# Two conditioned layers: gated scan, fast-weight attention and mixture-of-experts routing

A Trainium2 kernel in raw Bass, and a series of changes to it. Each change is traced through the code, then its result is given.

The kernel runs twelve phases, and each engine ends a phase in `finish`, where it drains, adds 1 to `phase_end` and waits for five increments per phase. Inside a phase, five hand-written queues run hardware loops (`Fori`) whose waits compute their thresholds from the loop index, so semaphores count upward through the whole program. Starting credits such as `pe.sem_inc(x_turned, 2)` let the first passes over double-buffered tiles go through. For the expert layers, `pool` copies row numbers into `idx_st` and gathers token rows by indirect DMA, `pe` transposes and multiplies into the four two-bank tensors `ps`, and `dve` adds biases. For the attention of the second layer, 4 × 8 steps update the weights `w_in` and `w_out`, which are set afresh for every `bp`.

## The inputs

The reference program's inputs, by name, type and shape:

~~~text
L0_attn_u: float32 [8, 512, 128]
L0_attn_dt: float32 [64]
L0_attn_A: float32 [64]
L0_attn_Bmat: float32 [128, 64]
L0_attn_C: float32 [64, 128]
L0_attn_D: float32 [128]
L0_attn_norm_w: float32 [128]
L0_ffn_w_red: float32 [128, 16]
L0_ffn_wg: float32 [8, 16]
L0_ffn_W1: float32 [8, 128, 256]
L0_ffn_b1: float32 [8, 256]
L0_ffn_W2: float32 [8, 256, 128]
L0_ffn_b2: float32 [8, 128]
L0_c: float32 [8, 128]
L0_wmod: float32 [128, 768]
L1_attn_Wq: float32 [1024, 128]
L1_attn_Wk: float32 [1024, 128]
L1_attn_Wv: float32 [1024, 128]
L1_attn_Wlr: float32 [32, 128]
L1_attn_Wbeta: float32 [32, 128]
L1_attn_Wo: float32 [128, 1024]
L1_attn_W_in_init: float32 [1, 64, 16, 64]
L1_attn_W_out_init: float32 [1, 64, 16, 64]
L1_ffn_Wg: float32 [128, 8]
L1_ffn_W1: float32 [8, 128, 512]
L1_ffn_b1: float32 [8, 512]
L1_ffn_W2: float32 [8, 512, 128]
L1_ffn_b2: float32 [8, 128]
L1_c: float32 [8, 128]
L1_wmod: float32 [128, 768]
~~~

## The kernel

This version passes the check below. Parts that the changes do not touch are left out, as marked.

~~~python
from contextlib import ExitStack
import concourse.bass as bass
from concourse import mybir
ALU = mybir.AluOpType
ACT = mybir.ActivationFunctionType
AX_X = mybir.AxisListType.X
F32 = mybir.dt.float32
BF16 = mybir.dt.bfloat16
I32 = mybir.dt.int32
ds = bass.ds
P = 128
B, L, C = 8, 512, 128
BP = B // 2
CH = 64
NC = L // CH
T = BP * NC
W8 = NC * C
S = 64
G = 16
E = 8
F0 = 256
F1 = 512
CAP = 256
H, D = 16, 64
HP = H // 2
HD = H * D
TILES0 = T + E
GRP = 4
SLOTS1 = E * CAP
LN_EPS, RMS_EPS = 1e-5, 1e-6
BASE_LR, BASE_WD = 0.001, 0.9
SA, CA, GA, SB, CB, GB = range(6)
class Chain:
    def __init__(self, eng, sem):
        self.eng, self.sem, self.base, self.k = eng, sem, 0, 0
    def link(self, ins):
        ins.then_inc(self.sem, 1)
        self.k += 1
        self.eng.wait_ge(self.sem, self.base + self.k)
    def enter(self, i, per):
        self.outer, self.per = self.base + self.k, per
        self.base, self.k = self.outer + i * per, 0
    def leave(self, n):
        assert self.k == self.per, (self.k, self.per)
        self.base, self.k = self.outer + n * self.per, 0
def program(nc, A):
    ctx = ExitStack()
    with ctx:
        def sb(name, shape, dt=F32):
            return ctx.enter_context(nc.sbuf_tensor(name, shape, dt))
        def sem(name):
            return ctx.enter_context(nc.semaphore(name))
# ... lines 53 to 69 left out
        def view(at, n, dt=F32):
            v = arena[:, at:at + n]
            return v if dt is F32 else v.bitcast(dt)
# ... lines 73 to 76 left out
        ps = [ctx.enter_context(nc.psum_tensor(f"ps{i}", [P, 1024], F32)) for i in range(4)]
# ... lines 78 to 137 left out
        h_dram = [nc.dram_tensor(f"h_rows{f}", (B * L, C), F32, kind="Internal").ap() for f in range(2)]
        o_dram = [nc.dram_tensor(f"o_rows{f}", (n, C), F32, kind="Internal").ap() for f, n in enumerate((TILES0 * P, SLOTS1))]
# ... lines 140 to 147 left out
        zs = view(5120, 2048)
        prob = view(7168, 2048)
        p_tok, pa, g_tok = view(9216, 1024), view(10240, 1024), view(11264, 1024)
        oT = view(12288, 1024)
        th = [view(13312 + 1024 * u, 1024) for u in range(2)]
        w_dec = view(15360, 4096)
        w_in, w_out, w_outT = view(19456, 2048), view(21504, 2048), view(23552, 2048)
        wd = view(25600, 1024)
        lr = view(26624, 1024)
        y_gated = small[:, 128:256]
        z_max, z_sum, z_rec = small[:, 256:288], small[:, 288:320], small[:, 320:352]
        s_sum = small[:, 352:368]
        phase_end, passed = sem("phase_end"), sem("passed")
        x_in, c_in, wm_in, a0_in = sem("x_in"), sem("c_in"), sem("wm_in"), sem("a0_in")
        dve_step2 = sem("dve_step2")
        consts_made, dve_step, act_step, pool_step = sem("consts_made"), sem("dve_step"), sem("act_step"), sem("pool_step")
        cond_tanh, cond_spread = sem("cond_tanh"), sem("cond_spread")
        mod_mm, mod_out = sem("mod_mm"), sem("mod_out")
        ln_centered, ln_squared, ln_var, ln_std, ln_scaled = (sem("ln_" + n) for n in ("centered", "squared", "var", "std", "scaled"))
        h_ready, h_turned, hT_ready, hT_used = (sem(n) for n in ("h_ready", "h_turned", "hT_ready", "hT_used"))
        a0_exp, a0_par, a0_sq, a0_up, a0_rms, a0_scan, a0_y, a0_gated, a0_yg_used = (
            sem("a0_" + n) for n in ("exp", "par", "sq", "up", "rms", "scan", "y", "gated", "yg_used"))
        a1_w, sel_made, wlb_in = sem("a1_w"), sem("sel_made"), sem("wlb_in")
        rt_mm, rt_tanh, rt_sum, rt_spread, rt_wd, rt_lr, rt_cred = (sem("rt_" + n) for n in ("mm", "tanh", "sum", "spread", "wd", "lr", "cred"))
        pe_z, pe_a, pe_vt, pe_kt, pe_pv, pe_pq, pe_pk, pe_pt, pe_o, pe_gout, pe_y, pe_gin, pe_wt = (
            sem("pe_" + n) for n in ("z", "a", "vt", "kt", "pv", "pq", "pk", "pt", "o", "gout", "y", "gin", "wt"))
        win_set, wout_set = sem("win_set"), sem("wout_set")
        z_centered, z_summed, pk_norm, silu_done, g_done, wout_new, y_scaled, win_new = (
            sem(n) for n in ("z_centered", "z_summed", "pk_norm", "silu_done", "g_done", "wout_new", "y_scaled", "win_new"))
        z_exp, vT_out, tanh_out, vtok_out, ktok_out, ptok_out, oT_out, woutT_out = (
            sem(n) for n in ("z_exp", "vT_out", "tanh_out", "vtok_out", "ktok_out", "ptok_out", "oT_out", "woutT_out"))
        pq_norm, v_scaled, k_scaled, dec_done, x_added = (sem(n) for n in ("pq_norm", "v_scaled", "k_scaled", "dec_done", "x_added"))
        h_stored = [sem(f"h_stored{u}") for u in range(2)]
        lg_mm, lg_out, ex_done, oh_done, cnt_done, rhs_ready, ids_mm, ids_ready, gw = (
            sem(n) for n in ("lg_mm", "lg_out", "ex_done", "oh_done", "cnt_done", "rhs_ready", "ids_mm", "ids_ready", "gw"))
        f0_w, f1_w, f1_b, pool_step2 = sem("f0_w"), sem("f1_w"), sem("f1_b"), sem("pool_step2")
        gathered = [sem(f"gathered{u}") for u in range(2)]
        x_turned, xg_ready, h_mm, hb_ready, hg_ready, hg_turned, hgT_ready, o_mm, o_ready = (
            sem("ex_" + n) for n in ("x_turned", "xg_ready", "h_mm", "hb_ready", "hg_ready", "hg_turned", "hgT_ready", "o_mm", "o_ready"))
        o_stored = [sem(f"o_stored{u}") for u in range(2)]
        back_in = [sem(f"back_in{u}") for u in range(2)]
        back_used, hot_made, hot_used = sem("back_used"), sem("hot_made"), sem("hot_used")
        out_sem = sem("out_sem")
        block = ctx.enter_context(nc.Block())
        def tiles(ap, i, n=NC):
            return ap[:, ds(i * (n * C), n * C)].rearrange("p (t c) -> p t c", c=C)
        def mod_of(l, bp, j):
            return mod[l][:, ds(bp * (6 * C) + j * C, C)]
        def over_tiles(ap, n=NC):
            return ap.unsqueeze(1).to_broadcast([P, n, C])
        def finish(eng, n):
            eng.drain().then_inc(phase_end, 1)
            eng.wait_ge(phase_end, 5 * n)
        def apart(eng):
            eng.sem_inc(passed, 1)
        @block.sync
        def _(sp):
            for b in range(B):
                bp, be = divmod(b, 2)
                sp.dma_start(x_sb[be * CH:(be + 1) * CH, bp * W8:(bp + 1) * W8].rearrange("p (t c) -> p t c", c=C),
                             A["L0_attn_u"][b].rearrange("(t p) c -> p t c", p=CH)).then_inc(x_in, 16)
            for l in range(2):
                sp.dma_start(ct[:, 8 * l:8 * l + 8], A[f"L{l}_cT"]).then_inc(c_in, 16)
                sp.dma_start(wm[l], A[f"L{l}_wmod"]).then_inc(wm_in, 16)
            col = lambda v: v.rearrange("(a b) -> a b", b=1)
            row = lambda v: v.rearrange("(a b) -> a b", a=1)
            for be in range(2):
# ... lines 215 to 233 left out
            def store_h(f, k):
                with sp.Fori(0, 2) as i:
                    for u in range(2):
                        bp = i * 2 + u
                        sp.wait_ge(h_ready, bp + (4 * k + 1))
                        sp.dma_start(h_dram[f][ds(bp * (NC * P), NC * P), :].rearrange("(t p) c -> p t c", p=P),
                                     h_st[u].rearrange("p (t c) -> p t c", c=C)).then_inc(h_stored[u], 16)
# ... lines 241 to 292 left out
        def _(pool):
# ... lines 294 to 318 left out
            chain.link(pool.memset(batch_bit[CH:P], 1.0))
            pool.sem_inc(consts_made, 1)
            for u in range(2):
                pool.sem_inc(h_stored[u], 16)
                pool.sem_inc(o_stored[u], 16)
            pool.sem_inc(h_turned, 2)
            finish(pool, 1)
            def add_shift(l, k, j, f=None):
                with pool.Fori(0, 2) as i:
                    for u in range(2):
                        bp = i * 2 + u
                        pool.wait_ge(ln_scaled, bp + (4 * k + 1))
                        pool.wait_ge(h_turned, bp + (4 * k + 1))
                        if f is not None:
                            pool.wait_ge(h_stored[u], i * 16 + (32 * f + 16))
                        pool.tensor_tensor(h_st[u].rearrange("p (t c) -> p t c", c=C), tiles(xc, bp),
                                           over_tiles(mod_of(l, bp, j)), ALU.add).then_inc(h_ready, 1)
                        yield bp
            for bp in add_shift(0, 0, SA):
                pass
            with pool.Fori(0, BP) as bp:
                pool.wait_ge(a0_gated, bp + 1)
                y3 = yg.rearrange("p (t c) -> p t c", c=C)
                chain.enter(bp, 1)
                chain.link(pool.tensor_tensor(y3, y3, over_tiles(ga_d[:, ds(bp * C, C)]), ALU.add))
                pool.tensor_tensor(tiles(x_sb, bp), tiles(x_sb, bp), y3, ALU.add).then_inc(a0_yg_used, 1)
            chain.leave(BP)
            finish(pool, 2)
            def gather_back(f, base):
                with pool.Fori(0, 2) as i:
                    for u in range(2):
                        bp = i * 2 + u
                        pool.wait_ge(back_used, bp + (4 * f + 1))
                        for k in range(f + 1):
                            for t in range(NC):
                                pool.tensor_copy(idx_st[8 * (2 * u + k) + t], slot_i[:, ds(bp * NC + (k * T + t), 1)]
                                                 ).then_inc(pool_step2, 1)
                        pool.wait_ge(pool_step2, bp * (NC * (f + 1)) + (base + NC * (f + 1)))
                        apart(pool)
                        for k in range(f + 1):
                            for t in range(NC):
                                pool.indirect_dma_start(
                                    back[2 * u + k][:, t * C:(t + 1) * C], None, o_dram[f][:, :],
                                    bass.IndirectOffsetOnAxis(ap=idx_st[8 * (2 * u + k) + t], axis=0),
                                    bounds_check=o_dram[f].shape[0] - 1, oob_is_err=False).then_inc(back_in[u], 16)
            for bp in add_shift(0, 1, SB, f=0):
                pass
            finish(pool, 3)
            finish(pool, 4)
            for u in range(2):
                pool.wait_ge(h_stored[u], 48)
            n0 = 0
            with pool.Fori(0, TILES0 // GRP // 2) as i:
                for u in range(2):
                    g = i * 2 + u
                    pool.wait_ge(x_turned, g + 1)
                    for t in range(GRP):
                        pool.tensor_copy(idx_st[GRP * u + t], ids_i[:, ds(g * GRP + t, 1)]).then_inc(pool_step2, 1)
                    pool.wait_ge(pool_step2, g * GRP + (n0 + GRP))
                    apart(pool)
                    for t in range(GRP):
                        pool.indirect_dma_start(gx[u][:, t * C:(t + 1) * C], None, h_dram[0][:, :],
                                                bass.IndirectOffsetOnAxis(ap=idx_st[GRP * u + t], axis=0),
                                                bounds_check=B * L - 1, oob_is_err=False).then_inc(gathered[u], 16)
            n0 += TILES0
            finish(pool, 5)
            gather_back(0, n0)
            n0 += T
            finish(pool, 6)
            chain.link(pool.memset(sel[0:64, :], 0.0))
            pool.affine_select(out=sel[0:64, :].rearrange("k (i p h m) -> k i p h m", i=2, p=HP, h=2),
                               in_=sel[0:64, :].rearrange("k (i p h m) -> k i p h m", i=2, p=HP, h=2),
                               compare_op=ALU.not_equal, fill=1.0, base=-2 * H,
                               pattern=[[-H, 2], [-2, HP], [-1, 2], [0, D]], channel_multiplier=1).then_inc(sel_made, 1)
            for bp in add_shift(1, 2, SA):
                pass
            finish(pool, 7)
            finish(pool, 8)
            pool.sem_inc(x_added, 1)
            with pool.Fori(0, BP) as bp:
                with pool.Fori(0, NC) as c:
                    t = bp * NC + c
                    pool.wait_ge(win_set, bp * 2 + 2)
                    pool.wait_ge(wout_set, bp * 4 + 4)
                    for be in range(2):
                        pool.wait_ge(win_new, t * 2 + (be + 1))
                        pool.wait_ge(wout_new, t * 2 + (be + 1))
                        for k, w in enumerate((w_in, w_out)):
                            last = pool.tensor_tensor(
                                w_dec[:, (2 * k + be) * 1024:(2 * k + be + 1) * 1024].rearrange("r (p c) -> r p c", c=P),
                                w[:, be * 1024:(be + 1) * 1024].rearrange("r (p c) -> r p c", c=P),
                                wd[:, ds(t * 32 + (16 * be + 8 * k), HP)].unsqueeze(2).to_broadcast([P, HP, P]), ALU.mult)
                        last.then_inc(dec_done, 1)
                    pool.wait_ge(z_summed, t * 2 + 2)
                    z4 = zs.rearrange("r (e p k n) -> r e p k n", e=2, p=HP, k=2)
                    r4 = z_rec.rearrange("r (e p k) -> r e p k", e=2, p=HP)
# ... lines 415 to 425 left out
                pass
            finish(pool, 10)
            for u in range(2):
                pool.wait_ge(h_stored[u], 80)
            pool.wait_ge(ids_ready, 2)
            with pool.Fori(0, E // 2) as i:
                for u in range(2):
                    e = i * 2 + u
                    pool.wait_ge(x_turned, e + (TILES0 // GRP + 1))
                    for t in range(2):
                        pool.tensor_copy(idx_st[2 * u + t], ids_i[:, ds(e + E * t, 1)]).then_inc(pool_step2, 1)
                    pool.wait_ge(pool_step2, e * 2 + (n0 + 2))
                    apart(pool)
                    for t in range(2):
                        pool.indirect_dma_start(gx1[u][:, t * C:(t + 1) * C], None, h_dram[1][:, :],
                                                bass.IndirectOffsetOnAxis(ap=idx_st[2 * u + t], axis=0),
                                                bounds_check=B * L - 1, oob_is_err=False).then_inc(gathered[u], 16)
            n0 += 2 * E
            finish(pool, 11)
            gather_back(1, n0)
            finish(pool, 12)
        @block.scalar
        def _(act):
            act.wait_ge(c_in, 32)
            act.activation(cth, ct, ACT.Tanh, scale=0.5).then_inc(cond_tanh, 1)
# ... lines 451 to 461 left out
            def squares_and_std(k):
                with act.Fori(0, BP) as i:
                    act.wait_ge(ln_centered, i + (4 * k + 1))
                    act.activation(tiles(sq, i), tiles(xc, i), ACT.Square).then_inc(ln_squared, 1)
                act.wait_ge(ln_var, 4 * (k + 1))
                act.activation(rstd, var, ACT.Sqrt, bias=ln_eps, scale=1.0 / C).then_inc(ln_std, 1)
# ... lines 468 to 482 left out
            def out_of_turn(k):
                with act.Fori(0, 2) as i:
                    for u in range(2):
                        bp = i * 2 + u
                        act.wait_ge(h_turned, bp + (4 * k + 3))
                        act.activation(hT_st[u], ps[u][:, :], ACT.Copy).then_inc(hT_ready, 1)
# ... lines 489 to 523 left out
            with act.Fori(0, BP) as bp:
                act.wait_ge(woutT_out, bp * (2 * NC) + 2)
                for be in range(2):
                    for k, w in ((1, w_out), (2, w_outT)):
                        act.activation(w[:, be * 1024:(be + 1) * 1024], w_init[:, k * 1024:(k + 1) * 1024],
                                       ACT.Copy).then_inc(wout_set, 1)
                with act.Fori(0, NC) as c:
                    t = bp * NC + c
# ... lines 532 to 560 left out
            with act.Fori(0, E) as e:
                act.wait_ge(x_turned, e + (g0 + 3))
                act.activation(xg1, ps[0][:, 0:2 * C], ACT.Copy).then_inc(xg_ready, 1)
                act.wait_ge(h_mm, e + (TILES0 + 1))
                for j in range(4):
                    last = act.activation(hg1[:, j * 256:(j + 1) * 256], ps[1][:, j * 256:(j + 1) * 256],
# ... lines 567 to 571 left out
        def _(dve):
# ... lines 573 to 605 left out
            def layer_norm(l, k, j):
                with dve.Fori(0, BP) as i:
                    chain.enter(i, 1)
                    chain.link(dve.tensor_reduce(sums[:, ds(i * NC, NC)], tiles(x_sb, i), AX_X, ALU.add))
                    dve.scalar_tensor_tensor(tiles(xc, i), sums[:, ds(i * NC, NC)].unsqueeze(2).to_broadcast([P, NC, C]),
                                             -1.0 / C, tiles(x_sb, i), ALU.mult, ALU.add).then_inc(ln_centered, 1)
                chain.leave(BP)
                with dve.Fori(0, BP) as i:
                    dve.wait_ge(ln_squared, i + (4 * k + 1))
                    dve.tensor_reduce(var[:, ds(i * NC, NC)], tiles(sq, i), AX_X, ALU.add).then_inc(ln_var, 1)
                dve.wait_ge(ln_std, k + 1)
                chain.link(dve.reciprocal(rstd, rstd))
                with dve.Fori(0, BP) as i:
                    chain.enter(i, 1)
                    chain.link(dve.tensor_tensor(tiles(xc, i), tiles(xc, i),
                                                 rstd[:, ds(i * NC, NC)].unsqueeze(2).to_broadcast([P, NC, C]), ALU.mult))
                    dve.tensor_tensor(tiles(xc, i), tiles(xc, i), over_tiles(mod_of(l, i, j)), ALU.mult
                                      ).then_inc(ln_scaled, 1)
                chain.leave(BP)
            layer_norm(0, 0, CA)
            with dve.Fori(0, BP) as bp:
# ... lines 627 to 633 left out
                dve.tensor_tensor(yg.rearrange("p (t c) -> p t c", c=C), ps[3][:, :].rearrange("p (t c) -> p t c", c=C),
                                  over_tiles(mod_of(0, bp, GA)), ALU.mult).then_inc(a0_gated, 1)
            chain.leave(BP)
            finish(dve, 2)
            def logits_out(k, dst):
                with dve.Fori(0, 2) as i:
                    for u in range(2):
                        bp = i * 2 + u
                        dve.wait_ge(lg_mm, bp + (4 * k + 1))
                        dve.tensor_copy(dst[:, ds(bp * (NC * E), NC * E)], ps[2][:, u * 512:u * 512 + NC * E]).then_inc(lg_out, 1)
            te = lambda ap: ap.rearrange("p (t e) -> p t e", e=E)
            over_e = lambda ap: ap.unsqueeze(2).to_broadcast([P, ap.shape[1], E])
# ... lines 646 to 651 left out
            chain.link(dve.reciprocal(wg_t[0:E, 2:3], wg_t[0:E, 1:2]))
            dve.tensor_scalar(wg_n[0:E, :], wg_s[0:E, :], wg_t[0:E, 2:3], None, ALU.mult).then_inc(gw, 1)
            dve.wait_ge(gw, 36)
            dve.tensor_copy(wg_t[0:16, :], ps[3][0:16, 0:E]).then_inc(gw, 1)
# ... lines 656 to 682 left out
            chain.link(dve.tensor_tensor(t_start[:, 0:E], t_end[:, 0:E], n_tiles[:, 0:E], ALU.subtract))
            chain.link(dve.tensor_scalar(t_start[:, 0:E], t_start[:, 0:E], float(P), None, ALU.mult))
            chain.link(dve.tensor_tensor(te(rank), te(rank), over_t(t_start[:, 0:E]), ALU.add))
            chain.link(dve.tensor_tensor(rank, rank, onehot, ALU.mult))
            chain.link(dve.tensor_reduce(slot_f, te(rank), AX_X, ALU.add))
            chain.link(dve.tensor_copy(slot_i[:, 0:T], slot_f))
            chain.link(dve.tensor_scalar(tile_i, slot_i[:, 0:T], 7, None, ALU.arith_shift_right))
            chain.link(dve.tensor_copy(tile_f, tile_i))
            chain.link(dve.scalar_tensor_tensor(row_f, tile_f, -float(P), slot_f, ALU.mult, ALU.add))
            c3 = n_cmp.rearrange("p (t e) -> p t e", e=E)
            chain.link(dve.tensor_tensor(c3, iota_t.unsqueeze(2).to_broadcast([P, 40, E]), over_t(t_end[:, 0:E], 40), ALU.is_ge))
            chain.link(dve.tensor_reduce(t_exp_f, c3, AX_X, ALU.add))
            chain.link(dve.tensor_scalar(t_exp_f, t_exp_f, float(E - 1), None, ALU.min))
            chain.link(dve.tensor_copy(t_exp_i, t_exp_f))
            t3 = tile_hot.rearrange("p (t s) -> p t s", s=40)
            r3 = t_rhs.rearrange("p (t k s) -> p t k s", k=2, s=40)
            chain.link(dve.tensor_tensor(t3, over_t(iota_t), tile_f.unsqueeze(2).to_broadcast([P, T, 40]), ALU.is_equal))
            dve.tensor_tensor(r3[:, :, 0, :], t3, tile_no.unsqueeze(2).to_broadcast([P, T, 40]), ALU.mult)
            dve.tensor_scalar(r3[:, :, 1, :], t3, part_no, None, ALU.mult).then_inc(rhs_ready, 1)
            with dve.Fori(0, T // 8) as i:
                dve.tensor_tensor(r_hot[:, ds(i * (8 * P), 8 * P)].rearrange("p (t s) -> p t s", s=P), over_t(iota_b[:, 0:P], 8),
                                  row_f[:, ds(i * 8, 8)].unsqueeze(2).to_broadcast([P, 8, P]), ALU.is_equal).then_inc(hot_made, 1)
            dve.wait_ge(ids_mm, 1)
            chain.link(dve.tensor_copy(id_f, ps[2][:, 0:80]))
            chain.link(dve.scalar_tensor_tensor(id_f[:, 0:40], id_f[:, 0:40], float(P), id_f[:, 40:80], ALU.mult, ALU.add))
            chain.link(dve.tensor_copy(ids_i, id_f[:, 0:40]))
            finish(dve, 4)
            dve.wait_ge(f0_w, 64)
            def add_bias1(g):
                for t in range(GRP):
                    e = dve.value_load(t_exp_i[0:1, ds(g * GRP + t, 1)], min_val=0, max_val=E - 1)
                    dve.wait_ge(h_mm, g * GRP + (t // 2 * 2 + 2))
                    dve.tensor_tensor(hb[:, t * F0:(t + 1) * F0], ps[1][:, t * F0:(t + 1) * F0], b1a[:, ds(e * F0, F0)],
                                      ALU.add).then_inc(hb_ready, 1)
            def turned_out(g):
                dve.wait_ge(hg_turned, g + 1)
                dve.tensor_copy(hgT, ps[2][:, :]).then_inc(hgT_ready, 1)
            def add_bias2(g, u, i):
                dve.wait_ge(o_stored[u], i * 16 + 16)
                apart(dve)
                for t in range(GRP):
                    e = dve.value_load(t_exp_i[0:1, ds(g * GRP + t, 1)], min_val=0, max_val=E - 1)
                    dve.wait_ge(o_mm, g * GRP + GRP)
                    dve.tensor_tensor(o_st[u][:, t * C:(t + 1) * C], ps[3][:, t * C:(t + 1) * C], b2a[:, ds(e * C, C)],
                                      ALU.add).then_inc(o_ready, 1)
            with dve.Fori(0, TILES0 // GRP // 2) as i:
                for u in range(2):
                    g = i * 2 + u
                    add_bias1(g)
                    turned_out(g)
                    add_bias2(g, u, i)
            finish(dve, 5)
            def combine(l, f, n_back):
                with dve.Fori(0, 2) as i:
                    for u in range(2):
# ... lines 738 to 742 left out
                        for k in range(f + 1):
                            w = (score if f == 0 else wk[:, k * T:(k + 1) * T])[:, ds(bp * NC, NC)]
                            dve.tensor_tensor(b3[k], b3[k], w.unsqueeze(2).to_broadcast([P, NC, C]), ALU.mult).then_inc(dve_step2, 1)
                        n = n_back + f + 1
# ... lines 747 to 792 left out
            with dve.Fori(0, BP) as bp:
                dve.wait_ge(win_new, bp * (2 * NC) + 2)
                for be in range(2):
                    dve.tensor_copy(w_in[:, be * 1024:(be + 1) * 1024], w_init[:, 0:1024]).then_inc(win_set, 1)
                with dve.Fori(0, NC) as c:
                    t = bp * NC + c
# ... lines 799 to 831 left out
                    def update(w, k, be, bank, done):
                        for h in range(2):
                            half = slice(h * D, h * D + D)
                            last = dve.tensor_tensor(
                                w[half, be * 1024:(be + 1) * 1024].rearrange("r (p c) -> r p c", c=P)[:, :, half],
                                w_dec[half, (2 * k + be) * 1024:(2 * k + be + 1) * 1024].rearrange("r (p c) -> r p c", c=P)[:, :, half],
                                ps[bank][half, :].rearrange("r (p c) -> r p c", c=P)[:, :, half], ALU.add)
                        last.then_inc(done, 1)
# ... lines 840 to 842 left out
                        update(w_out, 1, be, bank, wout_new)
                    dve.wait_ge(pe_y, t + 1)
                    dve.wait_ge(x_added, t + 1)
                    dve.tensor_tensor(y_gated, ps[1][:, 0:C], mod_of(1, bp, GA), ALU.mult).then_inc(y_scaled, 1)
                    for be, bank in ((0, 2), (1, 1)):
                        dve.wait_ge(pe_gin, t * 2 + (be + 1))
                        update(w_in, 0, be, bank, win_new)
            chain.base = chain.outer + T * chain.per
            chain.k = 0
            finish(dve, 9)
            layer_norm(1, 3, CB)
            logits_out(1, lg1)
            dve.wait_ge(lg_out, 10)
            chain.link(dve.tensor_reduce(mx, te(lg1), AX_X, ALU.max))
            dve.tensor_tensor(te(sh1), te(lg1), over_e(mx), ALU.subtract).then_inc(oh_done, 1)
            dve.wait_ge(ex_done, 2)
            chain.link(dve.tensor_reduce(e_sum, te(pr1), AX_X, ALU.add))
            chain.link(dve.reciprocal(e_sum, e_sum))
            chain.link(dve.tensor_tensor(te(pr1), te(pr1), over_e(e_sum), ALU.mult))
            top = [slot_f, tile_f]
            for k in range(2):
                hot = oh1[:, k * 256:(k + 1) * 256]
                chain.link(dve.tensor_reduce(top[k], te(pr1), AX_X, ALU.max))
                chain.link(dve.tensor_tensor(te(sh1), te(pr1), over_e(top[k]), ALU.is_equal))
                chain.link(dve.tensor_tensor(te(sh1), te(sh1), over_t(first_w), ALU.mult))
# ... lines 868 to 872 left out
            chain.link(dve.tensor_tensor(row_f, top[0], top[1], ALU.add))
            chain.link(dve.tensor_scalar(row_f, row_f, 1e-9, None, ALU.add))
            chain.link(dve.reciprocal(row_f, row_f))
            for k in range(2):
# ... lines 877 to 883 left out
            chain.link(dve.tensor_tensor(off1, both_t, own_t, ALU.subtract))
            chain.link(dve.tensor_scalar(off1, off1, batch_bit, None, ALU.mult))
            b4, o4 = (ap.rearrange("p (k b e) -> p k b e", k=2, b=BP) for ap in (both_t, off1))
            c2 = k3(cnt1)
# ... lines 888 to 908 left out
            for k in range(2):
                dve.tensor_tensor(r5[:, k * T:(k + 1) * T, 0, :], te(oh1[:, k * 256:(k + 1) * 256]), over_e(tile_no), ALU.mult)
            dve.tensor_scalar(r5[:, :, 1, :], te(oh1), part_no, None, ALU.mult).then_inc(rhs_ready, 1)
            with dve.Fori(0, T // 2) as i:
                for u in range(2):
# ... lines 914 to 937 left out
        def _(pe):
# ... lines 939 to 949 left out
            pe.wait_ge(consts_made, 1)
            pe.sem_inc(a0_yg_used, 1)
            finish(pe, 1)
            def turn(u, bp, k, last_use):
                pe.wait_ge(h_ready, bp + (4 * k + 1))
                for t in range(NC):
                    mm = pe.transpose(ps[u][:, t * P:(t + 1) * P], h_st[u][:, t * C:(t + 1) * C], ident[:, :])
                mm.then_inc(h_turned, 1)
            with pe.Fori(0, 2) as i:
                for u in range(2):
                    bp = i * 2 + u
                    turn(u, bp, 0, None)
                    pe.wait_ge(a0_sq, bp + 1)
                    for be in range(2):
                        pe.matmul(ps[2][be * S:(be + 1) * S, 0:L], ones_f[:, 0:S], hsq[:, be * L:(be + 1) * L],
                                  start=True, stop=True)
                    for be in range(2):
                        mm = pe.matmul(ps[2][be * S:(be + 1) * S, L:2 * L], nb, hT_st[u][:, be * L:(be + 1) * L],
                                       start=True, stop=True)
                    mm.then_inc(a0_up, 1)
                    pe.wait_ge(a0_scan, bp + 1)
                    apart(pe)
                    for t in range(NC):
                        for be in range(2):
                            half = slice(be * S, be * S + S)
                            mm = pe.matmul(ps[3][be * CH:(be + 1) * CH, t * C:(t + 1) * C],
                                           xs[half, t * CH:(t + 1) * CH], cmat[half, :], start=True, stop=True)
                    mm.then_inc(a0_y, 1)
            finish(pe, 2)
            def turn_and_gate(k, f, w):
                with pe.Fori(0, 2) as i:
                    for u in range(2):
                        bp = i * 2 + u
                        turn(u, bp, k, None)
                        pe.wait_ge(hT_ready, bp + (4 * k + 1))
                        pe.wait_ge(lg_out, bp + (4 * f + 1))
                        for t in range(NC):
                            mm = pe.matmul(ps[2][:, u * 512 + t * E:u * 512 + (t + 1) * E], hT_st[u][:, t * P:(t + 1) * P], w,
                                           start=True, stop=True)
                        mm.then_inc(lg_mm, 1)
# ... lines 990 to 993 left out
            pe.wait_ge(gw, 39)
            pe.sem_inc(lg_out, 2)
            turn_and_gate(1, 0, w_gate)
            pe.sem_inc(x_turned, 2)
            pe.sem_inc(back_used, 2)
            finish(pe, 3)
            pe.wait_ge(rhs_ready, 1)
# ... lines 1001 to 1011 left out
            def turn_x(g, u, i):
                pe.wait_ge(gathered[u], i * (16 * GRP) + 16 * GRP)
                for t in range(GRP):
                    mm = pe.transpose(ps[0][:, t * P:(t + 1) * P], gx[u][:, t * C:(t + 1) * C], ident[:, :])
                mm.then_inc(x_turned, 1)
            def first_product(g):
                pe.wait_ge(xg_ready, g + 1)
                for t in range(GRP):
                    e = pe.value_load(t_exp_i[0:1, ds(g * GRP + t, 1)], min_val=0, max_val=E - 1)
                    pe.matmul(ps[1][:, t * F0:(t + 1) * F0], xg[:, t * P:(t + 1) * P], w1a[:, ds(e * F0, F0)],
                              start=True, stop=True).then_inc(h_mm, 1)
            def turn_hidden(g):
                pe.wait_ge(hg_ready, g + 1)
                for t in range(2 * GRP):
                    mm = pe.transpose(ps[2][:, t * P:(t + 1) * P], hb[:, t * P:(t + 1) * P], ident[:, :])
                mm.then_inc(hg_turned, 1)
            def second_product(g):
                pe.wait_ge(hgT_ready, g + 1)
                apart(pe)
                for t in range(GRP):
                    e = pe.value_load(t_exp_i[0:1, ds(g * GRP + t, 1)], min_val=0, max_val=E - 1)
                    for j in range(2):
                        mm = pe.matmul(ps[3][:, t * C:(t + 1) * C], hgT[:, (2 * t + j) * P:(2 * t + j + 1) * P],
                                       w2a[:, ds(e * F0 + j * C, C)], start=(j == 0), stop=(j == 1))
                    mm.then_inc(o_mm, 1)
            with pe.Fori(0, TILES0 // GRP // 2) as i:
                for u in range(2):
                    g = i * 2 + u
                    turn_x(g, u, i)
                    first_product(g)
                    turn_hidden(g)
# ... lines 1043 to 1045 left out
            with pe.Fori(0, 2) as i:
                for u in range(2):
                    bp = i * 2 + u
                    pe.wait_ge(hT_ready, bp + (2 * BP - 1))
                    turn(u, bp, 2, None)
            pe.sem_inc(rt_sum, 2)
            finish(pe, 7)
            pe.wait_ge(wlb_in, 32)
# ... lines 1054 to 1067 left out
            mm.then_inc(rt_lr, 1)
            pe.sem_inc(win_new, 2)
            pe.sem_inc(wout_new, 2)
            pe.sem_inc(woutT_out, 2)
            finish(pe, 8)
            def project(j, bank, at, done):
                for p in range(HP):
                    mm = pe.matmul(ps[bank][:, p * P:(p + 1) * P], w_qkv[:, j * HD + p * P:j * HD + (p + 1) * P],
                                   hT[:, ds(at, P)], start=True, stop=True)
                mm.then_inc(done, 1)
            def turn_pairs(src, bank, done):
                for p in range(HP):
                    mm = pe.transpose(ps[bank][:, p * P:(p + 1) * P], src(p), ident[:, :])
                mm.then_inc(done, 1)
            def gradient(left, right, be, bank, done):
                half = slice(be * CH, be * CH + CH)
                for p in range(HP):
                    c = slice(p * P, (p + 1) * P)
                    mm = pe.matmul(ps[bank][:, c], left[half, c], right[half, c], start=True, stop=True)
                mm.then_inc(done, 1)
            pe.wait_ge(a1_w, 16 * 10)
            project(2, 0, 0, pe_pv)
            project(0, 1, 0, pe_pq)
            project(1, 2, 0, pe_pk)
            pe.wait_ge(vT_out, 1)
            with pe.Fori(0, BP) as bp:
                with pe.Fori(0, NC) as c:
                    t = bp * NC + c
                    pe.wait_ge(win_set, bp * 2 + 2)
                    pe.wait_ge(wout_set, bp * 4 + 4)
                    w4 = lambda w, be, p: w[:, be * 1024 + p * P:be * 1024 + (p + 1) * P]
                    pe.wait_ge(silu_done, t * 2 + 2)
                    for be in range(2):
                        pe.wait_ge(win_new, t * 2 + (be + 1))
                        pe.wait_ge(woutT_out, t * 2 + 1)
                        for p in range(HP):
                            mm = pe.matmul(ps[be][:, p * P:(p + 1) * P].rearrange("r (k n) -> r k n", k=2), w4(w_in, be, p),
                                           qk.rearrange("r (k p e n) -> r k p e n", k=2, p=HP, e=2)[:, :, p, be, :],
                                           start=True, stop=True)
                        mm.then_inc(pe_z, 1)
                    pe.wait_ge(woutT_out, t * 2 + 2)
                    pe.wait_ge(vT_out, t + 1)
# ... lines 1110 to 1158 left out
            pe.matmul(ps[3][:, 512:1024], own_ones, ohb1, start=True, stop=True)
            pe.wait_ge(lg_out, 10)
            pe.matmul(ps[2][:, 0:512], all_ones, ohb1, start=True, stop=True).then_inc(cnt_done, 1)
            pe.wait_ge(rhs_ready, 4)
            def slot_numbers(t, u, first, last):
                pe.wait_ge(hot_made, t + (T // 8 + 1))
                for k in range(2):
                    for j in range(2):
                        mm = pe.matmul(ps[0][:, j * 512:j * 512 + 16], pos_hot[u][:, k * CAP + j * P:k * CAP + (j + 1) * P],
                                       rhs1[:, ds((t + k * T) * 16, 16)], start=first and k == 0, stop=last and k == 1)
                mm.then_inc(hot_used, 1)
                return mm
# ... lines 1171 to 1181 left out
            with pe.Fori(0, E // 2) as i:
                for u in range(2):
# ... lines 1184 to 1190 left out
                    for j in range(4):
                        mm = pe.matmul(ps[1][:, j * 256:(j + 1) * 256], w1s[u][:, j * P:(j + 1) * P], xg1, start=True, stop=True)
                    mm.then_inc(h_mm, 1)
                    pe.wait_ge(hg_ready, e + (g0 + 1))
                    for t in range(2):
# ... lines 1196 to 1201 left out
INS = ["L0_attn_u", "L0_attn_dt", "L0_attn_A", "L0_attn_Bmat", "L0_attn_C", "L0_attn_D", "L0_attn_norm_w",
# ... lines 1203 to 1218 left out
def kernel(**inputs):
    import numpy as np
    import concourse.bacc as bacc
    from concourse.bass_utils import run_bass_kernel_spmd
    nc = bacc.Bacc("TRN2", target_bir_lowering=False, num_devices=1)
    arrays = layouts(inputs)
    A = {n: nc.dram_tensor(f"in_{n}", a.shape, mybir.dt.from_np(a.dtype), kind="ExternalInput").ap()
         for n, a in arrays.items()}
    A["out"] = nc.dram_tensor("out_x", (B, L, C), F32, kind="ExternalOutput").ap()
    program(nc, A)
    r = run_bass_kernel_spmd(nc, [{f"in_{n}": a for n, a in arrays.items()}], core_ids=[0])
    return r.results[0]["out_x"]
~~~

## The check

Each version is built for the chip and then run in the instruction-level simulator with its race detector on. The run must end, and the outputs must be finite and agree with the reference within bounds. A version can fail by a data race (a PSUM bank conflict among them), a semaphore race, a deadlock, NaN or inf, wrong values, a read of memory that it has not written, or a refusal by the build. The simulator fills memory that was never written with NaN and refuses most reads of bytes that still belong to an earlier tile.

## Change 1, to the kernel above

~~~diff
--- before.py
+++ after.py
@@ -852,7 +852,7 @@
             finish(dve, 9)
             layer_norm(1, 3, CB)
             logits_out(1, lg1)
-            dve.wait_ge(lg_out, 10)
+            dve.wait_ge(lg_out, 8)
             chain.link(dve.tensor_reduce(mx, te(lg1), AX_X, ALU.max))
             dve.tensor_tensor(te(sh1), te(lg1), over_e(mx), ALU.subtract).then_inc(oh_done, 1)
             dve.wait_ge(ex_done, 2)
~~~

The change lowers from 10 to 8 the `lg_out` count for which `dve` waits between `logits_out(1, lg1)` and the `tensor_reduce` over `lg1`. Two things are to be checked: whether `lg_out` at 8, with the increments of `pe` and the first `logits_out` counted, implies that all four copies into `lg1` are complete, and whether the queue order of `dve` alone makes those copies visible to the `tensor_reduce`.

`lg_out` receives 2 from `pe.sem_inc(lg_out, 2)`, 4 from the first `logits_out` and 4 from `logits_out(1, lg1)`, where each copy adds 1 when it completes. Before the second round the count is 6, so 8 shows that only its copies for `bp` = 0 and 1 are complete. Those fill columns 0 to 127 of `lg1`. The copies for `bp` = 2 and 3 write columns 128 to 191 and 192 to 255, while the `tensor_reduce` reads `te(lg1)`, which is 32 × 8 = 256 columns.

Both of those copies stand ahead of the reduction in the queue of `dve`. The Trainium skill's page on VectorE says that the drain between two operations is no data-visibility fence and that AWS's compiler treats a same-engine read after a write as needing a semaphore. `chain.link` waits only behind the reduction, on the reduction's own increment. The copy for `bp` = 2, out of `ps[2]` with `u = 0`, is thus the first write into `lg1` that nothing orders before the read: a data race on that buffer.

Verdict: it fails with a data race.

Result: the version failed with a data race.

~~~text
RaceCondition: Single-core race (core 0)
READ(arena) without proper synchronization with prior op WRITE(arena) which is DVE instruction #1081, but this READ is only synchronized with DVE instructions through #1080.
Prior Instruction I-3068 : DVE TensorCopy out=[dt.float32@arena_set:R[DVE_tmp_3075][[27648, 128], [1, 64]]] in=[dt.float32@ps2_set:[[1024, 128], [1, 64]]]  update:S[lg_out]++1
Current Instruction I-3094 : DVE TensorReduce wait:S[lg_out]>=8 out=[dt.float32@route_set:[[1024, 128], [1, 32]]] in=[dt.float32@arena_set+15488:[[27648, 128], [8, 32], [1, 8]]] op=AluOpType.max axis=AxisListType.X  update:S[dve_step]++1
~~~

## Change 2, to the kernel above

~~~diff
--- before.py
+++ after.py
@@ -435,7 +435,6 @@
                     for t in range(2):
                         pool.tensor_copy(idx_st[2 * u + t], ids_i[:, ds(e + E * t, 1)]).then_inc(pool_step2, 1)
                     pool.wait_ge(pool_step2, e * 2 + (n0 + 2))
-                    apart(pool)
                     for t in range(2):
                         pool.indirect_dma_start(gx1[u][:, t * C:(t + 1) * C], None, h_dram[1][:, :],
                                                 bass.IndirectOffsetOnAxis(ap=idx_st[2 * u + t], axis=0),
@@ -711,7 +710,7 @@
             def add_bias1(g):
                 for t in range(GRP):
                     e = dve.value_load(t_exp_i[0:1, ds(g * GRP + t, 1)], min_val=0, max_val=E - 1)
-                    dve.wait_ge(h_mm, g * GRP + (t // 2 * 2 + 2))
+                    dve.wait_ge(h_mm, g * GRP + (t + 1))
                     dve.tensor_tensor(hb[:, t * F0:(t + 1) * F0], ps[1][:, t * F0:(t + 1) * F0], b1a[:, ds(e * F0, F0)],
                                       ALU.add).then_inc(hb_ready, 1)
             def turned_out(g):
~~~

The change drops `apart(pool)` before the gathers into `gx1` and makes `add_bias1` wait for `h_mm` at `t + 1` instead of the end of each pair of products. Two things are to be checked: whether the gathers read `idx_st` only after its copies have landed, and whether no matmul writes the bank of `ps[1]` that `add_bias1` is reading.

The loops before the `gx1` gathers raise `pool_step2` by 40 and by 32, so n0 is 72 there. Each pass issues two copies into `idx_st` and waits for 2e + 74, which equals all increments issued so far. `apart(pool)` was a `sem_inc` that waited for nothing, so the wait alone keeps the gathers behind their indices. This place holds.

`ps[1]` is 1024 fp32 wide, two banks of 512. With F0 = 256, products 0 and 1 of a group share the first bank and products 2 and 3 the second. `first_product` issues its four matmuls with no wait on `dve` between them. The new threshold for `t = 0` is 4g + 1, so `dve` may read columns 0 to 255 once product 0 is complete, while product 1 writes columns 256 to 511. Both cover all 128 partitions of one bank, and nothing orders product 1 before the read. The Trainium skill's page on PSUM makes two engines in one bank and quadrant at once an error even on disjoint columns. The conflict appears at `g = 0`, `t = 0`; `t = 2`, waiting for 3, has the same fault.

Verdict: it fails with a data race.

Result: the version failed with a data race.

~~~text
PsumBankConflict: PSUM bank conflict (core 0): DVE READ(ps1) and the earlier PE WRITE(ps1) both use PSUM bank 2, partitions 0-31, and nothing orders them: the earlier instruction is PE instruction #234 and engine DVE is only synchronized with PE instructions through #233. Two engines may not access one 2048-byte PSUM bank within the same 32-partition quadrant at the same time, reads included and whether or not their bytes overlap (here partitions 0-127 on PE and 0-127 on DVE): the bank is one single-ported RAM per partition and the hardware does not arbitrate. On trn2 the NEFF runs to completion and NRT reports TRAINIUM_NC_ERROR_TYPE_PSUM_COLLISION (NRT_EXEC_COMPLETED_WITH_ERR, code 1004), a colliding read can return corrupted data and a colliding Activation or DVE write is mostly dropped; measured for every pairing of a PE write, an Activation read or write and a DVE read or write in one block, clean across quadrants and across banks. Order the two with a semaphore wait, or put them on different banks. (neuron-cc's scheduler fences such pairs, in a pass concourse does not run; Tile serializes the accesses to each PSUM bank.)
[cut]
~~~

## Change 3, to the kernel above

~~~diff
--- before.py
+++ after.py
@@ -1027,7 +1027,6 @@
                 mm.then_inc(hg_turned, 1)
             def second_product(g):
                 pe.wait_ge(hgT_ready, g + 1)
-                apart(pe)
                 for t in range(GRP):
                     e = pe.value_load(t_exp_i[0:1, ds(g * GRP + t, 1)], min_val=0, max_val=E - 1)
                     for j in range(2):
@@ -1091,10 +1090,10 @@
             project(1, 2, 0, pe_pk)
             pe.wait_ge(vT_out, 1)
             with pe.Fori(0, BP) as bp:
+                pe.wait_ge(win_set, bp * 2 + 2)
+                pe.wait_ge(wout_set, bp * 4 + 4)
                 with pe.Fori(0, NC) as c:
                     t = bp * NC + c
-                    pe.wait_ge(win_set, bp * 2 + 2)
-                    pe.wait_ge(wout_set, bp * 4 + 4)
                     w4 = lambda w, be, p: w[:, be * 1024 + p * P:be * 1024 + (p + 1) * P]
                     pe.wait_ge(silu_done, t * 2 + 2)
                     for be in range(2):
~~~

The change drops `apart(pe)` from `second_product` and moves the `win_set` and `wout_set` waits on `pe` from the inner loop to the head of each `bp` pass. Two things are to be checked: whether the `hgT_ready` wait alone orders the products into `ps[3]` after their inputs and earlier readers, and whether one wait per `bp` covers every read of `w_in` and `w_out` by `pe`.

`turned_out(g)` copies `ps[2]` into `hgT` and adds 1 to `hgT_ready` when the copy completes, so the wait for g + 1 puts the products behind their input. The earlier reader of `ps[3]` is `add_bias2(g - 1)`. It stands before `add_bias1(g)` and `turned_out(g)` in the queue of `dve`, which the Trainium skill's page on PSUM calls strict FIFO, so the count g + 1 comes from a later instruction than those reads. For `g = 0`, `finish` separates earlier phases with a drain. `apart(pe)` was a `sem_inc`; its absence removes no wait.

For each `bp`, `win_set` gains 2 from `dve` and `wout_set` gains 4 from `act`, and the thresholds are 2bp + 2 and 4bp + 4. At `c = 0` the moved waits come directly before the `silu_done` wait, where the inner loop had them. At `c` = 1 to 7 the counts have not fallen, so the order with the copies stands for all eight steps. Matmuls that read `w_in` after an `update` still wait for `win_new` at 2t + be + 1.

Verdict: it passes the check.

Result: the version passed the check.
